# A change to a kernel

A Trainium2 kernel in raw Bass. Each change is traced through the code before it is run; then its result is given, and at the end why.

## The inputs

From the reference program:

~~~python
kernel_name = 'mk_gps_d2_gnn_r8_1495c2'
~~~

The reference program's inputs, by name, type and shape:

~~~text
x: float32 [6250, 256]
src: int32 [200000]
dst: int32 [200000]
edge_type_8: int32 [200000]
node_type_4: int32 [6250]
L0_gnn_k_linears: float32 [4, 256, 256]
L0_gnn_q_linears: float32 [4, 256, 256]
L0_gnn_v_linears: float32 [4, 256, 256]
L0_gnn_a_linears: float32 [4, 256, 256]
L0_gnn_relation_att: float32 [8, 4, 64, 64]
L0_gnn_relation_msg: float32 [8, 4, 64, 64]
L0_gnn_relation_pri: float32 [8, 4]
L0_gnn_skip: float32 [4]
L0_mix_Wqkv: float32 [1536, 256]
L0_mix_Wout: float32 [256, 512]
L0_mix_bout: float32 [256]
L0_ffn_attention_mask: float32 [8, 1, 1, 512]
L0_ffn_wr: float32 [256, 1]
L0_ffn_br: float32 [1]
L0_ffn_w1: float32 [256, 1024]
L0_ffn_b1: float32 [1024]
L0_ffn_w2: float32 [1024, 256]
L0_ffn_b2: float32 [256]
L1_gnn_W1: float32 [256, 64]
L1_gnn_b1: float32 [64]
L1_gnn_g1: float32 [64]
L1_gnn_be1: float32 [64]
L1_gnn_W2: float32 [64, 2]
L1_gnn_b2: float32 [2]
L1_gnn_g2: float32 [2]
L1_gnn_be2: float32 [2]
L1_gnn_Wd: float32 [2, 256]
L1_gnn_bd: float32 [256]
L1_mix_w_norm1: float32 [256]
L1_mix_w_qkv: float32 [256, 768]
L1_mix_w_out: float32 [256, 256]
L1_mix_b_out: float32 [256]
L1_mix_w_norm2: float32 [256]
L1_ffn_Wr: float32 [256, 8]
L1_ffn_br: float32 [8]
L1_ffn_W1: float32 [8, 256, 256]
L1_ffn_b1: float32 [8, 256]
L1_ffn_g1: float32 [8, 256]
L1_ffn_be1: float32 [8, 256]
L1_ffn_m1: float32 [8, 256]
L1_ffn_v1: float32 [8, 256]
L1_ffn_W2: float32 [8, 256, 256]
L1_ffn_b2: float32 [8, 256]
L1_ffn_g2: float32 [8, 256]
L1_ffn_be2: float32 [8, 256]
L1_ffn_m2: float32 [8, 256]
L1_ffn_v2: float32 [8, 256]
L1_ffn_Wo: float32 [8, 256, 256]
L1_ffn_bo: float32 [8, 256]
~~~

## The kernel

This version passes the check below. Parts that the changes do not touch are left out, as marked.

~~~python
from contextlib import ExitStack
import numpy as np
import concourse.bass as bass
from concourse import mybir
F32 = mybir.dt.float32
I32 = mybir.dt.int32
BF16 = mybir.dt.bfloat16
U32 = mybir.dt.uint32
ALU = mybir.AluOpType
ACT = mybir.ActivationFunctionType
AX = mybir.AxisListType
P = 128
N = 6250
# ... lines 14 to 16 left out
NP = NT * P
NB = 50
BW = 126
RB = 13
T = RB * P
G = 8
GROUPS = 208
FULL = E // P
REST = E - FULL * P
NEG = -1.0e30
R, H, DK = 8, 4, 64
C_CNT, C_LAST, C_M, C_EX, C_V = 0, 1, 2, 6, 10
CW = C_V + D
NS = 52
# ... lines 31 to 35 left out
class Chain:
    def __init__(self, eng, sem):
        self.eng, self.sem, self.n, self.base = eng, sem, 0, 0
    def done(self, ins):
        ins.then_inc(self.sem, 1)
        self.n += 1
        return ins
    def settle(self):
        self.eng.wait_ge(self.sem, self.base + self.n)
    def link(self, ins):
        self.done(ins)
        self.settle()
    def enter(self, i, per):
        self.outer, self.per = self.n, per
        self.base, self.n = i * per + self.outer, 0
    def leave(self, count):
        assert self.n == self.per, (self.n, self.per)
        self.base, self.n = 0, self.outer + count * self.per
def wait_alone(eng, gate):
    eng.sem_inc(gate, 1)
def wait_after(eng, sems, i, s, back=0, per=1, less=0):
# ... lines 57 to 60 left out
def wait_count(eng, sem, count):
    if not (isinstance(count, int) and count <= 0):
        eng.wait_ge(sem, count)
# ... lines 64 to 78 left out
def index_tables(nc, sem, bank, c, dram, src, dst, etype, ntype):
    with ExitStack() as ctx:
        def sbt(name, shape, dt=F32):
            return ctx.enter_context(nc.sbuf_tensor(name, shape, dt))
# ... lines 83 to 91 left out
        later = sbt("tiles_later", [P, NB])
# ... lines 93 to 110 left out
        mask = sbt("mask_s", [P, RB, P + 1])
        key = sbt("key", [P, RB])
        cin = sbt("cin", [P, RB])
        cols = sbt("cols_s", [P, T // G, 3, G], F32)
        ends = sbt("ends_s", [P, T // G, 2, G], F32)
# ... lines 116 to 118 left out
        of_type, tri = sbt("of_type", [P, 4]), sbt("earlier", [P, P])
        tiles_i, tiles, first_tile = sbt("tiles_i", [P, 4], I32), sbt("tiles", [P, 4]), sbt("first_tile", [P, 4])
        base, fifty = sbt("base", [P, 4]), sbt("fifty", [P, 1])
        node, at = sbt("node_no", [P, NT]), sbt("at", [P, NT])
        at_i, at_of = sbt("at_i", [P, 3, NT], I32), sbt("at_of", [P, 2, NT])
        kind_f, kind_i = sbt("kind_f", [1, NS]), sbt("kind_i", [1, NS], I32)
        valid, order_f, order_i = sbt("valid", [P, NS]), sbt("order_f", [P, 2, NS]), sbt("order_i", [P, 2, NS], I32)
        place_hot = st[:].rearrange("p b c j -> p (b c j)")[:, 0:NT * P].rearrange("p (t n) -> p t n", n=P)
        tile_hot = cols[:].rearrange("p k c g -> p (k c g)")[:, 0:NT * NS].rearrange("p (t n) -> p t n", n=NS)
        types_cleared, types_in, tri_made, types_counted, types_spread, placed, sorted_, order_ready = (
            sem(x) for x in ("types_cleared", "types_in", "tri_made", "types_counted", "types_spread", "nodes_placed",
# ... lines 130 to 132 left out
        ready, gathered, turned, copied, stored = (sem(x) for x in (
            "step_tiles_ready", "step_rows_gathered", "columns_turned", "columns_copied", "tables_stored"))
        written, low_ready = sem("tile_rows_ready"), sem("low_ready")
        inblock = sem("block_columns_ready")
        block = ctx.enter_context(nc.Block())
        @block.sync
        def _(sp):
# ... lines 140 to 142 left out
            for n, (a, off) in enumerate(((dst, 0), (dst, 1), (src, 0), (etype, 0))):
                sp.dma_start(raw[:, n, 0:12, :], a[off:off + 12 * P * P].rearrange("(b p j) -> p b j", p=P, j=P)).then_inc(loaded, 16)
                rows = FULL - 12 * P
                sp.dma_start(raw[0:rows, n, 12, :],
                             a[off + 12 * P * P:off + FULL * P].rearrange("(p j) -> p j", j=P)).then_inc(loaded, 16)
                sp.dma_start(raw[rows:rows + 1, n, 12, 0:REST - off],
                             a[FULL * P + off:E].rearrange("(a j) -> a j", a=1)).then_inc(loaded, 16)
            last = dst[0:FULL * P].rearrange("(t j) -> t j", j=P)[:, P - 1:P]
            sp.dma_start(prev_i[1:P, 0:1], last[0:P - 1, :], allow_slow_non_contiguous=True).then_inc(loaded, 16)
            for b in range(1, RB):
                rows = min(P, FULL - (b * P - 1))
                sp.dma_start(prev_i[0:rows, b:b + 1], last[b * P - 1:b * P - 1 + rows, :],
                             allow_slow_non_contiguous=True).then_inc(loaded, 16)
# ... lines 156 to 159 left out
            sp.dma_start(dram["order"].rearrange("p a n -> p (a n)"), order_i[:].rearrange("p a n -> p (a n)")).then_inc(stored, 16)
            sp.dma_start(dram["valid"], valid[:]).then_inc(stored, 16)
            sp.dma_start(dram["kinds"].unsqueeze(0), kind_i[:]).then_inc(stored, 16)
            sp.wait_ge(inblock, 1)
            sp.dma_start(dram["rel_rows"].rearrange("(b p) j -> p b j", p=P), rel[:]).then_inc(stored, 16)
# ... lines 165 to 171 stand in the diff
                         cols[:].rearrange("p k c g -> p (k c g)")).then_inc(stored, 16)
            sp.dma_start(dram["ends"].rearrange("p k c g -> p (k c g)"),
# ... lines 174 to 180 stand in the diff
            v.memset(types_i[:], 9).then_inc(types_cleared, 1)
            v.memset(raw[:, 0:2, :, :], N).then_inc(filled, 1)
            v.memset(raw[:, 2:4, :, :], 0).then_inc(filled, 1)
            v.memset(prev_i[:], -1).then_inc(filled, 1)
            v.wait_ge(types_in, 16)
            v.wait_ge(c["ready"], c["n"])
            ch.done(v.tensor_scalar(fifty[:], c["pcol"][:], float(NT), 1.0, ALU.mult, ALU.add))
            ch.link(v.tensor_copy(types[:], types_i[:]))
            ch.done(v.tensor_scalar(node[:], c["iota"][:, 0:NT], fifty[:], None, ALU.add))
            for n in range(4):
                ch.done(v.tensor_scalar(is_type[:, n, :], types[:], float(n), None, ALU.is_equal))
            ch.settle()
            ch.done(v.scalar_tensor_tensor(node[:], types[:], 4.0, node[:], ALU.is_lt, ALU.mult))
            for n in range(4):
                ch.done(v.tensor_tensor_scan(rank[:, n, :], is_type[:, n, :], c["zero"][:, 0:NT], 0.0, ALU.add, ALU.add))
            ch.settle()
            v.tensor_copy(of_type[:], rank[:, :, NT - 1]).then_inc(types_counted, 1)
            v.wait_ge(types_spread, 1)
            ch.link(v.tensor_scalar(tiles_i[:], bank[4][:, 4:8], float(P - 1), None, ALU.add))
            ch.link(v.tensor_scalar(tiles_i[:], tiles_i[:], 7, None, ALU.logical_shift_right))
            ch.link(v.tensor_copy(tiles[:], tiles_i[:]))
            ch.link(v.tensor_tensor_scan(first_tile[:], tiles[:], c["zero"][:, 0:4], 0.0, ALU.add, ALU.add))
# ... lines 203 to 221 left out
            v.tensor_tensor(tile_hot, tile_hot, node[:].unsqueeze(2).broadcast_to([P, NT, NS]), ALU.mult).then_inc(placed, 1)
# ... lines 223 to 243 left out
            v.tensor_reduce(later[:, 0:NB - 1], cmp[:].rearrange("p r b -> p b r"), AX.X, ALU.add).then_inc(counted, 1)
# ... lines 245 to 252 left out
            ch.link(v.tensor_tensor_scan(first[:], wide[:], c["zero"][:, 0:NB], 0.0, ALU.add, ALU.add))
# ... lines 254 to 277 left out
            ch.done(v.tensor_copy(slot_i[:], c["pcol"][:]))
# ... lines 279 to 319 left out
        def _(g):
            g.wait_ge(c["ready"], c["n"])
            g.affine_select(out=tri[:], in_=c["ones"][:], compare_op=ALU.is_gt, fill=0.0, base=0, pattern=[[1, P]],
                            channel_multiplier=-1).then_inc(tri_made, 1)
# ... lines 324 to 326 left out
            for b in range(RB):
                g.indirect_dma_start(out=st[:, b, :, :].rearrange("p c j -> p (c j)"), out_offset=None,
                                     in_=dram["tile_rows"],
                                     in_offset=bass.IndirectOffsetOnAxis(ap=tile_i[:, b:b + 1].bitcast(U32), axis=0)
# ... lines 331 to 353 left out
    ident = sb("ident", [P, P])
# ... lines 355 to 357 left out
    pcol = sb("pcol", [P, 1])
# ... lines 359 to 361 left out
    zero = sb("zero", [P, 512])
# ... lines 363 to 365 left out
        def _(g):
            g.memset(ident[:], 0.0).then_inc(made, 1)
            g.iota(iota_i[:], pattern=[[1, P]], base=0, channel_multiplier=0).then_inc(made, 1)
            g.iota(pcol_i[:], pattern=[[0, 1]], base=0, channel_multiplier=1).then_inc(made, 1)
            g.iota(tile_no_i[:], pattern=[[P, RB]], base=0, channel_multiplier=1).then_inc(made, 1)
            g.wait_ge(made, 4)
            g.affine_select(out=ident[:], in_=ident[:], compare_op=ALU.not_equal, fill=1.0, base=0,
                            pattern=[[-1, P]], channel_multiplier=1).then_inc(ready, 1)
        @block.vector
        def _(v):
            v.wait_ge(made, 4)
            v.tensor_copy(iota[:], iota_i[:]).then_inc(ready, 1)
            v.tensor_copy(pcol[:], pcol_i[:]).then_inc(ready, 1)
            v.tensor_copy(tile_no[:], tile_no_i[:]).then_inc(ready, 1)
            v.memset(ones[:], 1.0).then_inc(ready, 1)
            v.memset(zero[:], 0.0).then_inc(ready, 1)
    return dict(ident=ident, iota=iota, pcol=pcol, tile_no=tile_no, ones=ones, zero=zero, ready=ready, n=6)
LT = 5
def layernorm_turned(nc, sem, name, bank, c, x_dram, xt, xn_dram=None):
    with ExitStack() as ctx:
        def sbt(nm, shape, dt=F32):
            return ctx.enter_context(nc.sbuf_tensor(f"{name}_{nm}", shape, dt))
# ... lines 388 to 397 left out
        x_in, stats_made, var_ready, sd_ready, rs_ready, xn_ready, turned, taken, stored = (
            pair(n) for n in ("x_in", "stats", "var", "sd", "rs", "xn", "turned", "taken", "stored"))
        eps_ready = sem(f"{name}_eps")
        gate = sem(f"{name}_gate")
        block = ctx.enter_context(nc.Block())
        rows = x_dram.rearrange("(g t p) d -> g p t d", p=P, t=LT)
        @block.sync
        def _(sp):
            with sp.Fori(0, groups // 2) as i:
                for s in range(2):
                    sp.wait_ge(xn_ready[s], i * LT)
                    sp.dma_start(x[:, s], rows[bass.ds(i * 2 + s, 1)].rearrange("g p t d -> (g p) t d")
                                 ).then_inc(x_in[s], 16)
        @block.gpsimd
        def _(g):
            if xn_dram is not None:
                out = xn_dram.rearrange("(g t p) d -> g p t d", p=P, t=LT)
                with g.Fori(0, groups // 2) as i:
                    for s in range(2):
                        g.wait_ge(xn_ready[s], i * LT + LT)
                        g.dma_start(out[bass.ds(i * 2 + s, 1)].rearrange("g p t d -> (g p) t d"), xn[:, s]
                                    ).then_inc(stored[s], 16)
                for s in range(2):
                    g.wait_ge(stored[s], groups // 2 * 16)
# ... lines 422 to 454 left out
        def _(a):
            a.wait_ge(eps_ready, 1)
            with a.Fori(0, groups // 2) as i:
                for s in range(2):
                    a.wait_ge(var_ready[s], i * LT + LT)
                    a.wait_ge(rs_ready[s], i)
                    a.activation(sd[:, s, :], mv[:, s, :, 1], ACT.Sqrt, bias=eps[:]).then_inc(sd_ready[s], 1)
        @block.tensor
        def _(t):
            with t.Fori(0, groups // 2) as i:
                for s in range(2):
                    t.wait_ge(taken[s], i * 6)
                    for n in range(LT):
                        t.wait_ge(xn_ready[s], i * LT + n + 1)
                        for cc in range(2):
                            ins = t.transpose(bank[3 * s + n // 2][:, (n % 2) * D + cc * P:(n % 2) * D + (cc + 1) * P],
                                              xn[:, s, n, cc * P:(cc + 1) * P], c["ident"][:])
                    ins.then_inc(turned[s], 1)
# ... lines 473 to 477 left out
        def sbt(nm, shape, dt=F32):
            return ctx.enter_context(nc.sbuf_tensor(f"nt_{nm}", shape, dt))
        def sems(*names):
            return (sem(f"nt_{n}") for n in names)
        order, kinds, valid = sbt("order", [P, 2, NS], I32), sbt("kinds", [1, NS], I32), sbt("valid", [P, NS])
# ... lines 483 to 506 left out
        order_in, w_in, wm_in, zeroed, w_turned, w_made, wm_turned, wo_turned, wm_ready = sems(
            "order_in", "w_in", "wm_in", "zeroed", "w_turned", "w_made", "wm_turned", "wo_turned", "wm_ready")
# ... lines 509 to 519 left out
        q_stored, stored = ([sem(f"nt_{n}{s}") for s in range(2)] for n in ("q_stored", "stored"))
        LOADS = 6 + 1 + 8
        block = ctx.enter_context(nc.Block())
# ... lines 523 to 846 left out
def attention_edges(nc, sem, psum, bank, c, dram):
    CHUNK = 16
    with ExitStack() as ctx:
        def sbt(nm, shape, dt=F32):
            return ctx.enter_context(nc.sbuf_tensor(f"ae_{nm}", shape, dt))
# ... lines 852 to 863 left out
        fwd = sbt("fwd", [G * H, P])
        mx = sbt("max", [G * H, P])
        diff = sbt("diff", [G * H, P])
        step_sums = sbt("step_sums", [P, PACK, CW])
        blocks = step_sums[0:1].rearrange("p m n -> p (m n)")[:, 0:T // 2].bitcast(I32)
# ... lines 869 to 873 left out
        rows_in, loaded, gathered, node_hot, expanded, scored, turned = (
            slots(n) for n in ("rows_in", "loaded", "gathered", "node_hot", "expanded", "scored", "turned"))
        maxed, back, exps, weighted, edge_hot, marked = (
            slots(n) for n in ("maxed", "back", "exps", "weighted", "edge_hot", "marked"))
        multiplied, swept, edge_far = slots("multiplied"), slots("swept"), slots("edge_far")
        factors = slots("factors")
        sum_made, sum_added, sum_copied = (sem(f"ae_{n}") for n in ("sum_made", "sum_added", "sum_copied"))
        carry_stored, acc_stored, gate = sem("ae_carry_stored"), sem("ae_acc_stored"), sem("ae_gate")
        t_gate = sem("ae_tensor_gate")
        chunk_in, index_ready, col_ready = (sem(f"ae_{n}") for n in ("chunk_in", "index_ready", "col_ready"))
        block = ctx.enter_context(nc.Block())
# ... lines 885 to 995 left out
            v.tensor_scalar(less_p[:], c["pcol"][:], -1.0, None, ALU.mult).then_inc(place_ready, 1)
# ... lines 997 to 1010 left out
        def _(a):
# ... lines 1012 to 1029 left out
            def mark(i, s):
                wait_after(a, scored, i, s)
                a.wait_ge(col_ready, i * SLOTS + s + 1)
                a.activation(kv[:, s, :, KC + C_LAST], col[:, s, 1, :], ACT.Copy).then_inc(marked[s], 1)
                a.activation(kv[:, s, :, KC + C_CNT], c["ones"][:, 0:G], ACT.Copy).then_inc(marked[s], 1)
# ... lines 1035 to 1052 left out
            def columns(i, s):
# ... lines 1054 to 1057 left out
                a.activation(col[:, s], in_chunk(k, slice(1, 3)), ACT.Copy).then_inc(col_ready, 1)
            def nodes(i, s):
                wait_after(a, rows_in, i, s, per=16)
# ... lines 1061 to 1068 left out
        def _(t):
# ... lines 1070 to 1079 left out
            def turn(i, s):
# ... lines 1081 to 1083 left out
                t.transpose(bank[6][0:G * H, 0:P], sc[:, s, :], c["ident"][:]).then_inc(turned[s], 1)
            def turn_back(i, s):
# ... lines 1086 to 1090 left out
                t.transpose(bank[6][:, P:P + G * H], mx[:], c["ident"][0:G * H, 0:G * H]).then_inc(back[s], 1)
            def total(i, s):
# ... lines 1093 to 1097 left out
                for n in range(G):
# ... lines 1099 to 1101 left out
                    ins = t.matmul(bank[4 + m % 2][:, 0:CW], ohs[:, n, :], kv[:, s, n, KC:2 * D],
# ... lines 1103 to 1106 left out
            t.wait_ge(packed_ready, 1)
            in_turns(t, GROUPS, SLOTS, ((2, look_up), (0, turn), (-1, total), (0, turn_back), (2, expand)))
BIG = float(1 << 24)
TOP = NB * BW - 1
def merge_carried(nc, sem, psum, bank, c, dram):
# ... lines 1112 to 1239 stand in the diff
            return ctx.enter_context(nc.sbuf_tensor(f"aa_{nm}", shape, dt))
        def sems(*names):
            return (sem(f"aa_{n}") for n in names)
        S = 8
        order, kinds = sbt("order", [P, 2, NS], I32), sbt("kinds", [1, NS], I32)
# ... lines 1245 to 1248 left out
        rows = sbt("rows", [P, S, CW])
# ... lines 1250 to 1256 left out
        order_in, w_in, sg_ready, wa_ready, agg_ready, turned, aggt_ready, made, out_ready, zeroed = sems(
            "order_in", "w_in", "sg_ready", "wa_ready", "agg_ready", "turned", "aggt_ready", "made", "out_ready", "zeroed")
        bounded, inverted, biased, cnt_in, sd_ready, dinv_ready = sems(
            "bounded", "inverted", "biased", "cnt_in", "sd_ready", "dinv_ready")
        rows_in, xr_in, xs_in, stored = ([sem(f"aa_{n}{s}") for s in range(S)] for n in ("rows_in", "xr_in", "xs_in", "stored"))
        block = ctx.enter_context(nc.Block())
        @block.sync
        def _(sp):
# ... lines 1265 to 1270 left out
            for j in range(NS):
# ... lines 1272 to 1275 left out
                if j == S - 1:
                    sp.dma_start(cnt[:], dram["sums"].rearrange("(t p) n -> p t n", p=P)[:, :, C_CNT],
                                 allow_slow_non_contiguous=True).then_inc(cnt_in, 16)
                    sp.dma_start(x_out[N:N + P, :], c["zero"][:, 0:D]).then_inc(zeroed, 16)
                    sp.dma_start(x_out[N + P:NP, :], c["zero"][0:NP - N - P, 0:D]).then_inc(zeroed, 16)
            sp.wait_ge(zeroed, 32)
        @block.gpsimd
        def _(g):
            def gather(j):
                wait_count(g, agg_ready, j - S + 1)
                g.indirect_dma_start(out=rows[:, j % S, :], out_offset=None, in_=dram["sums"],
                                     in_offset=bass.IndirectOffsetOnAxis(ap=order[:, 0, j:j + 1].bitcast(U32), axis=0)
                                     ).then_inc(rows_in[j % S], 16)
            def store(j):
                g.wait_ge(out_ready, j + 1)
                g.indirect_dma_start(out=x_out, in_=y[:, j % S, :], in_offset=None,
                                     out_offset=bass.IndirectOffsetOnAxis(ap=order[:, 1, j:j + 1].bitcast(U32), axis=0),
                                     bounds_check=N - 1, oob_is_err=False).then_inc(stored[j % S], 16)
# ... lines 1294 to 1302 left out
        def _(a):
            a.wait_ge(w_in, 64)
            a.activation(sg[:], skip[:], ACT.Sigmoid).then_inc(sg_ready, 1)
            for j in range(NS):
                a.wait_ge(turned, j + 1)
                wait_count(a, made, j - S + 1)
                a.activation(aggt[:, j % S].rearrange("p c n -> p (c n)"), bank[j % 4][:, 0:D], ACT.Copy).then_inc(aggt_ready, 1)
            a.wait_ge(cnt_in, 16)
            a.activation(dinv[:], cnt[:], ACT.Sqrt, bias=c["ones"][:, 0:1]).then_inc(sd_ready, 1)
# ... lines 1312 to 1379 left out
def routed_ffn(nc, sem, psum, bank, c, xt, w, dram, x_in, xn_in, x_out):
# ... lines 1381 to 1383 left out
    with ExitStack() as ctx:
        def sbt(nm, shape, dt=F32):
            return ctx.enter_context(nc.sbuf_tensor(f"rf_{nm}", shape, dt))
        def sems(*names):
            return (sem(f"rf_{n}") for n in names)
# ... lines 1389 to 1391 left out
        wcol, node = sbt("wcol", [P, NT]), sbt("node", [P, NT])
# ... lines 1393 to 1396 left out
        keys = sbt("keys", [P, 2, NT])
# ... lines 1398 to 1400 left out
        tri = sbt("tri", [P, P])
        before, tot, coef, more = sbt("before", [P, NT]), sbt("tot", [P, NT]), sbt("coef", [P, NT]), sbt("more", [P, 1])
# ... lines 1403 to 1406 left out
        router_in, w1_in, w2_in, scored, dve, iota_made, tri_made = sems(
            "router_in", "w1_in", "w2_in", "scored", "dve", "iota_made", "tri_made")
# ... lines 1409 to 1413 left out
        block = ctx.enter_context(nc.Block())
# ... lines 1415 to 1430 left out
        def _(g):
            g.iota(tile_i[:], pattern=[[P, NT]], base=0, channel_multiplier=1).then_inc(iota_made, 1)
            g.affine_select(out=tri[:], in_=c["ones"][:], compare_op=ALU.is_gt, fill=0.0, base=0, pattern=[[1, P]],
                            channel_multiplier=-1).then_inc(tri_made, 1)
            for k in range(NT):
                s = k % S
                g.wait_ge(out_ready, k + 1)
                g.dma_start(x_out[k * P:(k + 1) * P, :], o[:, s, :]).then_inc(slot_out[s], 16)
            for s in range(S):
                g.wait_ge(slot_out[s], NT // S * 16)
# ... lines 1441 to 1551 left out
                ch.link(v.tensor_tensor_scan(coef[:], tot[:], c["zero"][:, 0:NT], 0.0, ALU.add, ALU.add))
# ... lines 1553 to 1603 left out
        def sbt(nm, shape, dt=F32):
            return ctx.enter_context(nc.sbuf_tensor(f"lp_{nm}", shape, dt))
# ... lines 1606 to 1619 left out
        x_in, stats_made, var_ready, sd_ready, rs_ready, xn_ready, turned, taken, stored = (
            pair(n) for n in ("x_in", "stats", "var", "sd", "rs", "xn", "turned", "taken", "stored"))
        squared, y_made, y_ready, y_stored = (pair(n) for n in ("squared", "y_made", "y_ready", "y_stored"))
        eps_ready, w_in, rms_ready, rms_done = (sem(f"lp_{n}") for n in ("eps", "w_in", "rms_ready", "rms_done"))
        gate = sem("lp_gate")
        block = ctx.enter_context(nc.Block())
        rows = x_dram.rearrange("(g t p) d -> g p t d", p=P, t=LT)
        @block.sync
        def _(sp):
            sp.dma_start(wf[:], w1.rearrange("(c p) n -> p c n", p=P)).then_inc(w_in, 16)
            def load(i, s):
                wait_after(sp, xn_ready, i, s, 2, per=LT)
                sp.dma_start(x[:, s], rows[i * 2 + s]).then_inc(x_in[s], 16)
            spelled_out(groups, 2, ((0, load),))
# ... lines 1634 to 1736 left out
        def sbt(nm, shape, dt=F32):
            return ctx.enter_context(nc.sbuf_tensor(f"g1_{nm}", shape, dt))
        def sems(*names):
            return (sem(f"g1_{n}") for n in names)
# ... lines 1741 to 1745 left out
        row = sbt("row", [P, S, G, W])
        ends = sbt("ends", [P, GROUPS, 2, G])
# ... lines 1748 to 1751 left out
        blocks = sbt("blocks", [1, T // 2], I32)
        packed_f, packed = sbt("packed_f", [1, T // G]), sbt("packed", [1, T // G], I32)
        zrow = sbt("zrow", [NP - NB * BW, W])
# ... lines 1755 to 1759 left out
        node, valid = sbt("node_i", [P, NT], I32), sbt("valid", [P, NT])
# ... lines 1761 to 1770 left out
        blocks_in, cleared, added, stored, gate = sems("blocks_in", "cleared", "added", "stored", "gate")
# ... lines 1772 to 1774 left out
        w_ready, xs_ready, projected, z_ready, v_ready, exped, pos, both, k_ready, summed = sems(
            "w_ready", "xs_ready", "projected", "z_ready", "v_ready", "exped", "pos", "both", "k_ready", "summed")
        kvd_ready, joined, kvm_ready = sems("kvd_ready", "joined", "kvm_ready")
        dens, q_ready, q_turned, qt_ready, mixed, h_ready, ss_ready, sd_ready, roots, biased, partial, scaled, o_ready = sems(
            "dens", "q_ready", "q_turned", "qt_ready", "mixed", "h_ready", "ss_ready", "sd_ready", "roots", "biased",
            "partial", "scaled", "o_ready")
        x_loaded, xn_loaded, o_stored = pair("x_loaded"), pair("xn_loaded"), pair("o_stored")
        block = ctx.enter_context(nc.Block())
# ... lines 1783 to 2042 left out
        def sbt(nm, shape, dt=F32):
            return ctx.enter_context(nc.sbuf_tensor(f"{name}_{nm}", shape, dt))
        def sems(*names):
            return (sem(f"{name}_{n}") for n in names)
# ... lines 2047 to 2049 left out
        node, valid = sbt("node_i", [P, NT], I32), sbt("valid", [P, NT])
        part, mu, sd, eps = sbt("part", [P, W]), sbt("mu", [P, W]), sbt("sd", [P, W]), sbt("eps", [P, 1])
        w_in, dve, iota_made, part_ready, mean_made, var_ready, sd_ready, out_ready, stored = sems(
            "w_in", "dve", "iota_made", "part_ready", "mean_made", "var_ready", "sd_ready", "out_ready", "stored")
        on_chip = w_next is None
        loads = 5 - 2 * on_chip + (w_next is not None)
        block = ctx.enter_context(nc.Block())
        @block.sync
        def _(sp):
            if not on_chip:
                sp.dma_start(h[:], sums_in.rearrange("(t p) n -> p t n", p=P)).then_inc(w_in, 16)
                sp.dma_start(o[:], own.rearrange("(t p) n -> p t n", p=P)).then_inc(w_in, 16)
            for n, x in enumerate(w):
                sp.dma_start(vec[:, n, :], x.unsqueeze(0).broadcast_to([P, W])).then_inc(w_in, 16)
            if w_next is not None:
                sp.dma_start(wnx[:].rearrange("p a b -> p (a b)"),
                             w_next.rearrange("a b -> (a b)").unsqueeze(0).broadcast_to([P, W * 2])).then_inc(w_in, 16)
        @block.gpsimd
        def _(g):
            g.iota(node[:], pattern=[[P, NT]], base=0, channel_multiplier=1).then_inc(iota_made, 1)
        @block.tensor
        def _(t):
            for n in range(2):
                t.wait_ge(part_ready, n + 1)
                t.matmul(bank[0][:, 0:W], c["ones"][:], part[:], start=True, stop=True).then_inc(mean_made, 1)
        @block.scalar
        def _(a):
            a.wait_ge(var_ready, 1)
            a.activation(sd[:], part[:], ACT.Sqrt, bias=eps[:]).then_inc(sd_ready, 1)
# ... lines 2079 to 2119 left out
        def sbt(nm, shape, dt=F32):
            return ctx.enter_context(nc.sbuf_tensor(f"{name}_{nm}", shape, dt))
# ... lines 2122 to 2134 left out
        x_in, added, stored = ([sem(f"{name}_{n}{s}") for s in range(3)] for n in ("x_in", "added", "stored"))
        eps_ready, w_in, gate = (sem(f"{name}_{n}") for n in ("eps", "w_in", "gate"))
        block = ctx.enter_context(nc.Block())
        rows = r_dram.rearrange("(g t p) d -> g p t d", p=P, t=LT)
        out = x_out.rearrange("(g t p) d -> g p t d", p=P, t=LT)
        @block.sync
        def _(sp):
            for n in range(2):
                sp.dma_start(vec[:, n, :], w_graph[n].unsqueeze(0).broadcast_to([P, D])).then_inc(w_in, 16)
            def load(i, s):
                k = i * 2 + s
                wait_after(sp, xn_ready, i, s, 3, per=LT)
                wait_count(sp, stored[k % 3], k // 3 * 16)
                sp.dma_start(x[:, k % 3], rows[k]).then_inc(x_in[k % 3], 16)
            spelled_out(groups, 2, ((0, load),))
        @block.gpsimd
        def _(g):
            def store(i, s):
                k = i * 2 + s
                g.wait_ge(added[k % 3], (k // 3 + 1) * 2 * LT)
                g.dma_start(out[k], x[:, k % 3]).then_inc(stored[k % 3], 16)
            spelled_out(groups, 2, ((0, store),))
            for s in range(3):
                g.wait_ge(stored[s], (groups - s + 2) // 3 * 16)
# ... lines 2159 to 2228 left out
        def sbt(nm, shape, dt=F32):
            return ctx.enter_context(nc.sbuf_tensor(f"gn_{nm}", shape, dt))
        def sems(*names):
            return (sem(f"gn_{n}") for n in names)
        ends = sbt("ends", [P, GROUPS, 2, G])
# ... lines 2234 to 2414 left out
NE = 8
EPS_EXP = 1e-3
def expert_mixture(nc, sem, psum, bank, c, xt, w, x_in, out):
    with ExitStack() as ctx:
        def sbt(nm, shape, dt=F32):
            return ctx.enter_context(nc.sbuf_tensor(f"em_{nm}", shape, dt))
        def sems(*names):
            return (sem(f"em_{n}") for n in names)
# ... lines 2423 to 2459 left out
        def _(g):
            with g.Fori(0, NI - 1) as i:
                g.wait_ge(y_added, i * 2 * NE + 2 * NE)
                g.dma_start(out[bass.ds(i * 2 * P, 2 * P), :].rearrange("(t p) d -> p t d", p=P), o[:]).then_inc(stored, 16)
            g.wait_ge(y_added, NI * 2 * NE)
            g.dma_start(out[(NT - 2) * P:N, :], o[0:ROW_LAST, 0, :]).then_inc(stored, 16)
            g.wait_ge(stored, 16 * NI)
# ... lines 2467 to 2542 left out
        def _(v):
# ... lines 2544 to 2559 left out
            v.tensor_tensor(we[:], we[:], top[:].unsqueeze(2).broadcast_to([P, NT, NE]), ALU.subtract).then_inc(centred, 1)
# ... lines 2561 to 2565 left out
            with v.Fori(0, NI) as i:
# ... lines 2567 to 2589 left out
                ch.leave(NI)
def stage(build, nc, *args):
    taken = []
    def sem(name):
        taken.append(nc.alloc_semaphore(name=name))
        return taken[-1]
# ... lines 2596 to 2599 left out
def graph_network(nc, args, out):
    def scratch(name, shape, dt=F32):
        return nc.dram_tensor(name, shape, dt).ap()
    L0 = {k[3:]: v for k, v in args.items() if k.startswith("L0_")}
    L1 = {k[3:]: v for k, v in args.items() if k.startswith("L1_")}
    gnn0, mix0, ffn0 = ({k[4:]: v for k, v in L0.items() if k.startswith(g)} for g in ("gnn_", "mix_", "ffn_"))
# ... lines 2606 to 2612 stand in the diff
        kinds=scratch("tile_types", (NS,), I32), x_sorted=scratch("x_sorted", (NS * P, D)),
        xt_kept=scratch("xt_kept", (P, 2, NS * P)), low=scratch("source_places", (T, P), BF16), pair_sums=scratch("pair_sums", (T, P)),
        narrow=scratch("narrow_sums", (2, NP)))
    x1, x2, x3 = (scratch(f"x{n + 1}", (NP, D)) for n in range(3))
    xn1, xn2 = scratch("xn1", (NP, D)), scratch("xn2", (NP, D))
    r3, y1, s1 = scratch("r3", (NP, D)), scratch("y1", (NP, HID)), scratch("s1", (NP, HID))
    with ExitStack() as ctx:
        def sb(name, shape, dt=F32):
            return ctx.enter_context(nc.sbuf_tensor(name, shape, dt))
        psum = ctx.enter_context(nc.psum_tensor("psum", [P, 8, 512], F32))
        bank = [psum[:, b, :] for b in range(8)]
# ... lines 2624 to 2628 left out
        stage(node_tables, nc, psum, bank, c, dram, args["x"], dict(
# ... lines 2630 to 2664 left out
~~~

## The check

Each version is built for the chip and then run in the instruction-level simulator with its race detector on. The run must end, and the outputs must be finite and agree with the reference within bounds. A version can fail by a data race, a semaphore race, a deadlock, NaN or inf, wrong values, a read of memory that it has not written, or a refusal by the build. The simulator fills memory that was never written with NaN and refuses most reads of bytes that still belong to an earlier tile.

## Change 1, to the kernel above

~~~diff
--- before.py
+++ after.py
@@ -165,7 +165,8 @@
             for b in range(RB):
                 sp.dma_start(dram["mask"][b * P:(b + 1) * P, :, :],
                              mask[:, b, :].unsqueeze(1).broadcast_to([P, H, P + 1])).then_inc(stored, 16)
-            sp.dma_start(dram["keys"].rearrange("(b p) -> p b", p=P), key[:], allow_slow_non_contiguous=True).then_inc(stored, 16)
+            sp.dma_start(dram["keys"][0:T].rearrange("(b p) -> p b", p=P), key[:], allow_slow_non_contiguous=True).then_inc(stored, 16)
+            sp.dma_start(dram["keys"][T:T + P].unsqueeze(0), c["zero"][0:1, 0:P]).then_inc(stored, 16)
             sp.dma_start(dram["blocks"].rearrange("(b p) -> p b", p=P), blk_i[:], allow_slow_non_contiguous=True).then_inc(stored, 16)
             sp.wait_ge(copied, RB)
             sp.dma_start(dram["cols"].rearrange("p k c g -> p (k c g)"),
@@ -174,7 +175,7 @@
                          ends[:].rearrange("p k c g -> p (k c g)")).then_inc(stored, 16)
             sp.wait_ge(low_ready, 1)
             sp.dma_start(dram["low"].rearrange("(b p) j -> p b j", p=P), low[:]).then_inc(stored, 16)
-            sp.wait_ge(stored, 16 * (9 + RB))
+            sp.wait_ge(stored, 16 * (10 + RB))
         @block.vector
         def _(v):
             ch = Chain(v, dve)
@@ -1112,128 +1113,154 @@
     with ExitStack() as ctx:
         def sbt(nm, shape, dt=F32):
             return ctx.enter_context(nc.sbuf_tensor(f"mc_{nm}", shape, dt))
-        row = sbt("row", [P, CW])
-        keyc, keyr = sbt("keyc", [P, 1]), sbt("keyr", [P, P])
-        eq, pen, tri, up = sbt("eq", [P, P]), sbt("pen", [P, P]), sbt("tri", [P, P]), sbt("up", [P, P])
-        later, valid, gi_f, si_f = sbt("later", [P, 1]), sbt("valid", [P, 1]), sbt("gi_f", [P, 1]), sbt("si_f", [P, 1])
-        gi, si = sbt("gi", [P, 1], I32), sbt("si", [P, 1], I32)
-        off, meff, mt, x4 = sbt("off", [P, 1]), sbt("meff", [P, H]), sbt("mt", [H, P]), sbt("x4", [P, H, P])
-        ms, dw, w = sbt("ms", [P, H]), sbt("dw", [P, H]), sbt("w", [P, H])
-        node, mm, mn = sbt("node", [P, CW]), sbt("mm", [P, H]), sbt("mn", [P, H])
-        dab, ab, add = sbt("dab", [P, 2, H]), sbt("ab", [P, 2, H]), sbt("add", [P, CW])
+        def sems(*names):
+            return (sem(f"mc_{n}") for n in names)
+        rows, node, tot = sbt("rows", [P, RB, CW]), sbt("node", [P, RB, CW]), sbt("tot", [P, RB, CW])
+        keyc, keyn, keyr = sbt("keyc", [P, RB]), sbt("keyn", [P, RB]), sbt("keyr", [P, T])
+        key4, ends = sbt("key4", [H, T]), sbt("ends", [H, T + 1])
+        fwd, mx = sbt("fwd", [H, T]), sbt("max", [H, T])
+        eq, chain_hot = sbt("eq", [P, RB, P]), sbt("chain_hot", [P, RB, P])
+        valid, more, gi_f, si_f = (sbt(n, [P, RB]) for n in ("valid", "more", "gi_f", "si_f"))
+        gi, si = sbt("gi", [P, RB], I32), sbt("si", [P, RB], I32)
+        final_p, before = sbt("final_p", [P, 1]), sbt("before", [P, RB])
+        off, off_n = sbt("off", [P, RB]), sbt("off_n", [P, RB])
+        meff, ms, dw, w = (sbt(n, [P, RB, H]) for n in ("meff", "ms", "dw", "w"))
+        mm, mn = sbt("mm", [P, RB, H]), sbt("mn", [P, RB, H])
+        dab, ab = sbt("dab", [P, 2, RB, H]), sbt("ab", [P, 2, RB, H])
         zrow = sbt("zrow", [NP - NB * BW, CW])
-        (rows_in, keys_in, zeroed, zstored, dve, indexed, node_in, merged, scattered, tri_made) = (
-            sem(f"mc_{n}") for n in ("rows_in", "keys_in", "zeroed", "zstored", "dve", "indexed", "node_in", "merged",
-                                     "scattered", "tri_made"))
-        m_ready, m_turned, mt_ready, m_spread, dw_ready, w_ready, scaled, added, dab_ready, ab_ready = (
-            sem(f"mc_{n}") for n in ("m_ready", "m_turned", "mt_ready", "m_spread", "dw_ready", "w_ready", "scaled",
-                                     "added", "dab_ready", "ab_ready"))
-        gate = sem("mc_gate")
+        keys_in, next_in, spread_in, four_in, zeroed, zstored, dve, indexed, node_in = sems(
+            "keys_in", "next_in", "spread_in", "four_in", "zeroed", "zstored", "dve", "indexed", "node_in")
+        m_ready, m_turned, swept, m_back, dw_ready, w_ready, scaled, hots_ready = sems(
+            "m_ready", "m_turned", "swept", "m_back", "dw_ready", "w_ready", "scaled", "hots_ready")
+        dab_ready, ab_ready, added, kept, merged, scattered = sems(
+            "dab_ready", "ab_ready", "added", "kept", "merged", "scattered")
+        CUTS = (0, 4, 8, RB)
+        rows_in = [sem(f"mc_rows_in{n}") for n in range(3)]
         block = ctx.enter_context(nc.Block())
         assert T == GROUPS * G
+        def heads(x, a, b):
+            return x[:, a:b, C_V:CW].rearrange("p b (h d) -> p b h d", h=H)
+        def over_heads(x, a, b):
+            return x[:, a:b].unsqueeze(3).broadcast_to([P, b - a, H, DK])
         @block.sync
         def _(sp):
+            sp.dma_start(keyc[:], dram["keys"][0:T].rearrange("(b p) -> p b", p=P), allow_slow_non_contiguous=True).then_inc(keys_in, 16)
+            sp.dma_start(key4[:], dram["keys"][0:T].unsqueeze(0).broadcast_to([H, T])).then_inc(four_in, 16)
+            for n in range(3):
+                a, b = CUTS[n], CUTS[n + 1]
+                sp.dma_start(rows[:, a:b], dram["carry"][a * P:b * P, :].rearrange("(b p) n -> p b n", p=P)).then_inc(rows_in[n], 16)
+            sp.dma_start(keyn[:], dram["keys"][1:T + 1].rearrange("(b p) -> p b", p=P), allow_slow_non_contiguous=True).then_inc(next_in, 16)
+            sp.dma_start(keyr[:], dram["keys"][0:T].unsqueeze(0).broadcast_to([P, T])).then_inc(spread_in, 16)
             sp.wait_ge(zeroed, 1)
             sp.dma_start(dram["sums"][NB * BW:NP, :], zrow[:]).then_inc(zstored, 16)
             sp.wait_ge(zstored, 16)
-            with sp.Fori(0, RB) as b:
-                sp.wait_ge(merged, b)
-                sp.dma_start(row[:], dram["carry"][bass.ds(b * P, P), :]).then_inc(rows_in, 16)
-                sp.dma_start(keyc[:], dram["keys"][bass.ds(b * P, P)].unsqueeze(1), allow_slow_non_contiguous=True
-                             ).then_inc(keys_in, 16)
-                sp.dma_start(keyr[:], dram["keys"][bass.ds(b * P, P)].unsqueeze(0).broadcast_to([P, P])
-                             ).then_inc(keys_in, 16)
         @block.gpsimd
         def _(g):
-            g.memset(pen[:], 1.0).then_inc(tri_made, 1)
-            g.wait_ge(tri_made, 1)
-            g.affine_select(out=tri[:], in_=pen[:], compare_op=ALU.is_gt, fill=0.0, base=0, pattern=[[1, P]],
-                            channel_multiplier=-1).then_inc(tri_made, 1)
-            g.memset(zrow[:], 0.0).then_inc(zeroed, 1)
-            with g.Fori(0, RB) as b:
-                g.wait_ge(indexed, b + 1)
-                g.wait_ge(scattered, b * 16)
-                wait_alone(g, gate)
-                g.indirect_dma_start(out=node[:], out_offset=None, in_=dram["sums"],
-                                     in_offset=bass.IndirectOffsetOnAxis(ap=gi[:].bitcast(U32), axis=0)).then_inc(node_in, 16)
-                g.wait_ge(merged, b + 1)
-                wait_alone(g, gate)
-                g.indirect_dma_start(out=dram["sums"], in_=add[:], in_offset=None,
-                                     out_offset=bass.IndirectOffsetOnAxis(ap=si[:].bitcast(U32), axis=0),
-                                     bounds_check=TOP, oob_is_err=False).then_inc(scattered, 16)
+            g.wait_ge(indexed, 1)
+            for b in range(RB):
+                g.indirect_dma_start(out=node[:, b, :], out_offset=None, in_=dram["sums"],
+                                     in_offset=bass.IndirectOffsetOnAxis(ap=gi[:, b:b + 1].bitcast(U32), axis=0)).then_inc(node_in, 16)
+            for n in range(3):
+                g.wait_ge(merged, n + 1)
+                for b in range(CUTS[n], CUTS[n + 1]):
+                    g.indirect_dma_start(out=dram["sums"], in_=node[:, b, :], in_offset=None,
+                                         out_offset=bass.IndirectOffsetOnAxis(ap=si[:, b:b + 1].bitcast(U32), axis=0),
+                                         bounds_check=TOP, oob_is_err=False).then_inc(scattered, 16)
             g.wait_ge(scattered, RB * 16)
+        @block.scalar
+        def _(a):
+            a.wait_ge(dw_ready, 1)
+            a.activation(w[:], dw[:], ACT.Exp).then_inc(w_ready, 1)
+            a.wait_ge(dab_ready, 2)
+            a.activation(ab[:], dab[:], ACT.Exp).then_inc(ab_ready, 1)
+            for b in range(RB):
+                a.wait_ge(added, b + 1)
+                a.activation(tot[:, b, :], bank[5 + b % 2][:, 0:CW], ACT.Copy).then_inc(kept, 1)
         @block.vector
         def _(v):
             ch = Chain(v, dve)
-            v.wait_ge(tri_made, 2)
-            with v.Fori(0, RB) as b:
-                ch.enter(b, 23)
-                v.wait_ge(keys_in, b * 32 + 32)
-                v.wait_ge(scattered, b * 16)
-                ch.done(v.tensor_scalar(eq[:], keyr[:], keyc[:], None, ALU.is_equal))
-                ch.link(v.tensor_scalar(valid[:], keyc[:], 0.0, None, ALU.is_ge))
-                ch.done(v.tensor_scalar(pen[:], eq[:], -1.0, -NEG, ALU.add, ALU.mult))
-                ch.done(v.tensor_tensor(up[:], eq[:], tri[:], ALU.mult))
-                ch.done(v.scalar_tensor_tensor(gi_f[:], keyc[:], float(-TOP), valid[:], ALU.add, ALU.mult))
-                ch.link(v.tensor_scalar(si_f[:], valid[:], -BIG, BIG, ALU.mult, ALU.add))
-                ch.done(v.tensor_scalar(gi[:], gi_f[:], float(TOP), None, ALU.add))
-                ch.link(v.tensor_reduce(later[:], up[:], AX.X, ALU.max))
-                ch.link(v.scalar_tensor_tensor(si_f[:], later[:], BIG, si_f[:], ALU.mult, ALU.max))
-                v.tensor_scalar(si[:], si_f[:], keyc[:], 0.0, ALU.add, ALU.max).then_inc(indexed, 1)
-                v.wait_ge(rows_in, b * 16 + 16)
-                ch.link(v.tensor_scalar(off[:], row[:, C_LAST:C_LAST + 1], -1.0, -NEG, ALU.add, ALU.mult))
-                v.tensor_scalar(meff[:], row[:, C_M:C_EX], off[:], None, ALU.add).then_inc(m_ready, 1)
-                v.wait_ge(m_turned, b + 1)
-                v.tensor_copy(mt[:], bank[0][0:H, 0:P]).then_inc(mt_ready, 1)
-                v.wait_ge(m_spread, b + 1)
-                ch.link(v.tensor_tensor(x4[:], bank[1].rearrange("p (h n) -> p h n", h=H),
-                                        pen[:].unsqueeze(1).broadcast_to([P, H, P]), ALU.add))
-                ch.link(v.tensor_reduce(ms[:], x4[:], AX.X, ALU.max))
-                v.wait_ge(m_ready, b + 1)
-                v.tensor_tensor(dw[:], meff[:], ms[:], ALU.subtract).then_inc(dw_ready, 1)
-                v.wait_ge(w_ready, b + 1)
-                v.tensor_tensor(row[:, C_EX:C_V], row[:, C_EX:C_V], w[:], ALU.mult).then_inc(scaled, 1)
-                rv = row[:, C_V:CW].rearrange("p (h d) -> p h d", h=H)
-                v.tensor_tensor(rv, rv, w[:].unsqueeze(2).broadcast_to([P, H, DK]), ALU.mult).then_inc(scaled, 1)
-                v.wait_ge(node_in, b * 16 + 16)
-                ch.link(v.tensor_scalar(off[:], node[:, C_LAST:C_LAST + 1], -1.0, -NEG, ALU.add, ALU.mult))
-                ch.link(v.tensor_scalar(mm[:], node[:, C_M:C_EX], off[:], None, ALU.add))
-                ch.link(v.tensor_tensor(mn[:], mm[:], ms[:], ALU.max))
-                ch.done(v.tensor_copy(node[:, C_M:C_EX], mn[:]))
-                v.tensor_tensor(dab[:, 0, :], mm[:], mn[:], ALU.subtract).then_inc(dab_ready, 1)
-                v.tensor_tensor(dab[:, 1, :], ms[:], mn[:], ALU.subtract).then_inc(dab_ready, 1)
-                v.wait_ge(ab_ready, b + 1)
-                v.wait_ge(added, b + 1)
-                nv, av = (x[:, C_V:CW].rearrange("p (h d) -> p h d", h=H) for x in (node, add))
-                sv = bank[2][:, C_V:CW].rearrange("p (h d) -> p h d", h=H)
-                ch.done(v.tensor_tensor(node[:, C_EX:C_V], node[:, C_EX:C_V], ab[:, 0, :], ALU.mult))
-                ch.done(v.tensor_tensor(nv, nv, ab[:, 0, :].unsqueeze(2).broadcast_to([P, H, DK]), ALU.mult))
-                ch.done(v.tensor_tensor(add[:, C_EX:C_V], bank[2][:, C_EX:C_V], ab[:, 1, :], ALU.mult))
-                ch.done(v.tensor_tensor(av, sv, ab[:, 1, :].unsqueeze(2).broadcast_to([P, H, DK]), ALU.mult))
-                ch.done(v.tensor_copy(add[:, C_CNT:C_CNT + 1], bank[2][:, C_CNT:C_CNT + 1]))
-                ch.link(v.memset(add[:, C_LAST:C_EX], 0.0))
-                ch.link(v.tensor_tensor(add[:], add[:], node[:], ALU.add))
-                v.tensor_scalar(add[:, C_LAST:C_LAST + 1], add[:, C_LAST:C_LAST + 1], 1.0, None, ALU.min).then_inc(merged, 1)
-                ch.leave(RB)
-        @block.scalar
-        def _(a):
-            with a.Fori(0, RB) as b:
-                a.wait_ge(dw_ready, b + 1)
-                a.activation(w[:], dw[:], ACT.Exp).then_inc(w_ready, 1)
-                a.wait_ge(dab_ready, b * 2 + 2)
-                a.activation(ab[:], dab[:], ACT.Exp).then_inc(ab_ready, 1)
+            v.wait_ge(keys_in, 16)
+            ch.done(v.tensor_scalar(final_p[:], c["pcol"][:], float(P - 1), None, ALU.is_equal))
+            ch.link(v.tensor_scalar(valid[:], keyc[:], 0.0, None, ALU.is_ge))
+            ch.link(v.scalar_tensor_tensor(gi_f[:], keyc[:], float(-TOP), valid[:], ALU.add, ALU.mult))
+            v.tensor_scalar(gi[:], gi_f[:], float(TOP), None, ALU.add).then_inc(indexed, 1)
+            v.wait_ge(four_in, 16)
+            ch.done(v.memset(ends[:, 0:1], NEG))
+            ch.done(v.memset(ends[:, T:T + 1], NEG))
+            ch.link(v.tensor_tensor(ends[:, 1:T], key4[:, 1:T], key4[:, 0:T - 1], ALU.not_equal))
+            ch.done(v.tensor_scalar(ends[:, 1:T], ends[:, 1:T], NEG, None, ALU.mult))
+            for n in range(3):
+                a, b = CUTS[n], CUTS[n + 1]
+                v.wait_ge(rows_in[n], 16)
+                ch.link(v.tensor_scalar(off[:, a:b], rows[:, a:b, C_LAST], -1.0, -NEG, ALU.add, ALU.mult))
+                v.tensor_tensor(meff[:, a:b], rows[:, a:b, C_M:C_EX], off[:, a:b].unsqueeze(2).broadcast_to([P, b - a, H]), ALU.add
+                                ).then_inc(m_ready, 1)
+            v.wait_ge(next_in, 16)
+            ch.done(v.tensor_scalar(si_f[:], valid[:], -BIG, BIG, ALU.mult, ALU.add))
+            ch.link(v.tensor_tensor(more[:], keyc[:], keyn[:], ALU.is_equal))
+            ch.link(v.scalar_tensor_tensor(si_f[:], more[:], BIG, si_f[:], ALU.mult, ALU.max))
+            ch.link(v.tensor_tensor(si_f[:], si_f[:], keyc[:], ALU.add))
+            ch.done(v.tensor_scalar(si[:], si_f[:], 0.0, None, ALU.max))
+            ch.done(v.tensor_scalar(before[:], keyc[:], 7.0, final_p[:], ALU.add, ALU.mult))
+            ch.settle()
+            ch.link(v.tensor_scalar(before[:], before[:], -7.0, None, ALU.add))
+            v.wait_ge(m_turned, RB)
+            all4 = psum[0:H].rearrange("p b n -> p (b n)")[:, 0:T]
+            ch.link(v.tensor_tensor_scan(fwd[:], ends[:, 0:T], all4, NEG, ALU.add, ALU.max))
+            v.tensor_tensor_scan(mx[:, ::-1], ends[:, 1:T + 1][:, ::-1], fwd[:, ::-1], NEG, ALU.add, ALU.max).then_inc(swept, 1)
+            v.wait_ge(spread_in, 16)
+            for b in range(RB):
+                r = keyr[:, b * P:(b + 1) * P]
+                ins = v.tensor_scalar(eq[:, b, :], r, keyc[:, b:b + 1], None, ALU.is_equal)
+                if b:
+                    ch.done(ins)
+                    ins = v.tensor_scalar(chain_hot[:, b, :], r, before[:, b - 1:b], None, ALU.is_equal)
+                ins.then_inc(hots_ready, 1)
+            v.wait_ge(m_back, 1)
+            ch.link(v.tensor_copy(ms[:].rearrange("p b h -> p (b h)"), bank[4][:, 0:RB * H]))
+            v.tensor_tensor(dw[:], meff[:], ms[:], ALU.subtract).then_inc(dw_ready, 1)
+            v.wait_ge(w_ready, 1)
+            for n in range(3):
+                a, b = CUTS[n], CUTS[n + 1]
+                ch.link(v.tensor_tensor(rows[:, a:b, C_EX:C_V], rows[:, a:b, C_EX:C_V], w[:, a:b], ALU.mult))
+                v.tensor_tensor(heads(rows, a, b), heads(rows, a, b), over_heads(w, a, b), ALU.mult).then_inc(scaled, 1)
+            v.wait_ge(node_in, RB * 16)
+            ch.link(v.tensor_scalar(off_n[:], node[:, :, C_LAST], -1.0, -NEG, ALU.add, ALU.mult))
+            ch.link(v.tensor_tensor(mm[:], node[:, :, C_M:C_EX], off_n[:].unsqueeze(2).broadcast_to([P, RB, H]), ALU.add))
+            ch.link(v.tensor_tensor(mn[:], mm[:], ms[:], ALU.max))
+            v.tensor_tensor(dab[:, 0], mm[:], mn[:], ALU.subtract).then_inc(dab_ready, 1)
+            v.tensor_tensor(dab[:, 1], ms[:], mn[:], ALU.subtract).then_inc(dab_ready, 1)
+            v.wait_ge(ab_ready, 1)
+            for n in range(3):
+                a, b = CUTS[n], CUTS[n + 1]
+                ch.done(v.tensor_tensor(heads(node, a, b), heads(node, a, b), over_heads(ab[:, 0], a, b), ALU.mult))
+                ch.done(v.tensor_tensor(node[:, a:b, C_EX:C_V], node[:, a:b, C_EX:C_V], ab[:, 0, a:b], ALU.mult))
+                v.wait_ge(kept, b)
+                ch.done(v.tensor_tensor(heads(rows, a, b), heads(tot, a, b), over_heads(ab[:, 1], a, b), ALU.mult))
+                ch.done(v.tensor_tensor(rows[:, a:b, C_EX:C_V], tot[:, a:b, C_EX:C_V], ab[:, 1, a:b], ALU.mult))
+                ch.done(v.tensor_tensor(node[:, a:b, C_CNT], node[:, a:b, C_CNT], tot[:, a:b, C_CNT], ALU.add))
+                ch.settle()
+                v.tensor_tensor(node[:, a:b, C_EX:CW], node[:, a:b, C_EX:CW], rows[:, a:b, C_EX:CW], ALU.add).then_inc(merged, 1)
         @block.tensor
         def _(t):
-            with t.Fori(0, RB) as b:
-                t.wait_ge(m_ready, b + 1)
-                t.transpose(bank[0][0:H, 0:P], meff[:], c["ident"][:]).then_inc(m_turned, 1)
-                t.wait_ge(mt_ready, b + 1)
-                for h in range(H):
-                    ins = t.matmul(bank[1][:, h * P:(h + 1) * P], c["ident"][0:H, h:h + 1].broadcast_to([H, P]), mt[:],
-                                   start=True, stop=True)
-                ins.then_inc(m_spread, 1)
-                t.wait_ge(scaled, b * 2 + 2)
-                t.matmul(bank[2][:, 0:CW], eq[:], row[:], start=True, stop=True).then_inc(added, 1)
+            for b in range(RB):
+                n = sum(b >= x for x in CUTS[1:3])
+                t.wait_ge(m_ready, n + 1)
+                t.transpose(bank[b // 4][0:H, b % 4 * P:(b % 4 + 1) * P], meff[:, b, :], c["ident"][:]).then_inc(m_turned, 1)
+            t.wait_ge(swept, 1)
+            for b in range(RB):
+                ins = t.transpose(bank[4][:, b * H:(b + 1) * H], mx[:, b * P:(b + 1) * P], c["ident"][0:H, 0:H])
+            ins.then_inc(m_back, 1)
+            for b in range(RB):
+                n = sum(b >= x for x in CUTS[1:3])
+                t.wait_ge(hots_ready, b + 1)
+                t.wait_ge(scaled, n + 1)
+                wait_count(t, kept, b - 1)
+                ins = t.matmul(bank[5 + b % 2][:, 0:CW], eq[:, b, :], rows[:, b, :], start=True, stop=b == 0)
+                if b:
+                    t.wait_ge(kept, b)
+                    ins = t.matmul(bank[5 + b % 2][:, 0:CW], chain_hot[:, b, :], tot[:, b - 1, :], start=False, stop=True)
+                ins.then_inc(added, 1)
 def after_attention(nc, sem, psum, bank, c, wmix, w, dram, x_out, dinv):
     with ExitStack() as ctx:
         def sbt(nm, shape, dt=F32):
@@ -2606,7 +2633,7 @@
     gnn1, mix1, ffn1 = ({k[4:]: v for k, v in L1.items() if k.startswith(g)} for g in ("gnn_", "mix_", "ffn_"))
     dram = dict(
         tile_rows=scratch("tile_rows", (T, 5 * P)), rel_rows=scratch("rel_rows", (T, P)),
-        mask=scratch("run_ends", (T, H, P + 1)), keys=scratch("carry_keys", (T,)), blocks=scratch("step_blocks", (T,), I32),
+        mask=scratch("run_ends", (T, H, P + 1)), keys=scratch("carry_keys", (T + P,)), blocks=scratch("step_blocks", (T,), I32),
         cols=scratch("edge_columns", (P, T // G, 3, G)), ends=scratch("edge_ends", (P, T // G, 2, G)), table=scratch("edge_table", (R * N, 2 * D)),
         q=scratch("queries", (NP, D)), sums=scratch("node_sums", (NP, CW)), carry=scratch("carried", (T, CW)),
         order=scratch("node_order", (P, 2, NS), I32), valid=scratch("valid_nodes", (P, NS)),
~~~

### Trace

1. Hunks in order.
- Index stage, sync: `keys` is stored to `[0:T]`, and a new store of `c["zero"][0:1, 0:P]` fills `[T:T+P]`.
- Final wait on `stored`: 9+RB becomes 10+RB.
- `merge_carried` is rewritten. The per-block loop goes; all 13 blocks are held at once in `rows`, `node` and `tot`. Two scans run over `psum` banks 0-3, bank 4 takes the turned-back maxima, and banks 5/6 take the sums.
- Its semaphores are `keys_in`, `next_in`, `spread_in`, `four_in`, `zeroed`, `zstored`, `indexed`, `node_in`, `m_ready`, `m_turned`, `swept`, `m_back`, `dw_ready`, `w_ready`, `scaled`, `hots_ready`, `dab_ready`, `ab_ready`, `added`, `kept`, `merged`, `scattered`, and three `rows_in`.
- `keys` scratch grows from T to T+P.

2. `stored` count. The stores are order, valid, kinds, rel_rows, RB masks, keys, pad, blocks, cols, ends and low. Without the masks that is 10, so 10+13=23 and the wait is 16*23. It matches. The pad reaches entry T=1664, which `keyn` reads as its last element through `[1:T+1]`; the scratch holds 1792. `c["zero"]` is written by the vector engine, and the printed `sp.wait_ge(inblock, 1)` stands before the pad store. The printed vector stream does wait for `c["ready"]` before producing its results.

3. Forward maxima. Block b's transpose goes to `bank[b // 4]`, columns `b % 4 * P`: b=0 is bank 0 column 0, b=7 is bank 1 column 384, b=12 is bank 3 column 0. `all4` takes 0..1663, which is 3*512+128, so exactly those columns. Vector waits `m_turned` ≥ 13. The tensor waits on `m_ready` are 1 for b=0..3, 2 for b=4..7 and 3 for b=8..12, agreeing with `CUTS`. The scan has one PSUM input and one SBUF input, within the limit of one tensor input from PSUM that the Trainium skill's page "PSUM — Partial Sum Buffer" states for VectorE.

4. `ends` arithmetic. Both end columns are NEG and the interior is 0 or NEG after the in-place multiply. Initial NEG plus NEG is -2e30, finite. The in-place multiply is a `done`, and later links settle on it before the first scan. `fwd` is linked before the reverse scan. Closed.

5. Is `eq[:, b]` ordered before the matmul, given that for b ≥ 1 only the following `chain_hot` write increments `hots_ready`? The `eq` write is `ch.done`. After the loop, `ch.link(v.tensor_copy(ms...` settles on every chained instruction, and only later does `.then_inc(scaled, 1)` happen. Tensor waits `scaled` ≥ n+1 as well, so all the `eq` writes are covered through that wait.

6. Banks 5/6. At b=0 the wait count is -1, so it is skipped. At b=1 it is 0, bank 6 is written, then `kept` ≥ 1 precedes the read of `tot[:, 0]`. At b=2 `kept` ≥ 1 frees bank 5. At b=12 `kept` ≥ 11 frees bank 5 from b=10, then `kept` ≥ 12 precedes the chain matmul. Scalar copies b-1 after `added` ≥ b, from the other bank. No cycle and no shared bank: closed.

7. Index values. An invalid key gives BIG-1 in `si`, above `TOP`=6299, so it is skipped; `gi` becomes `TOP`. `before` is -7 outside partition 127, matching no key of -1 or more. Whether equal keys are always contiguous depends on the left-out lines that make `key`; that stays open.

8. Gathers and scatters. Gathers wait for `indexed`; 13 of them reach 208 on `node_in`, and vector waits 13*16=208. All merging follows that wait, so every gather ends before the first scatter. The final `scattered` wait is 208 likewise. Both waits take the full total, as the Trainium skill's page "DMA: Bandwidth & Descriptors" requires of DMA completion counts.

9. Removed instructions and their waits. The old gpsimd stream held `g.memset(zrow[:], 0.0).then_inc(zeroed, 1)`, and that line is removed. The sync stream still has `sp.wait_ge(zeroed, 1)` followed by the store from `zrow[:]`. Does any new line write `zrow` or raise `zeroed`?
- gpsimd: starts at `g.wait_ge(indexed, 1)`, then the gathers incrementing `node_in`, then the scatters incrementing `scattered`. No memset.
- scalar: increments `w_ready`, `ab_ready`, `kept`.
- vector: its two memsets address `ends[:, 0:1]` and `ends[:, T:T + 1]`; its increments go to `dve`, `indexed`, `m_ready`, `swept`, `hots_ready`, `dw_ready`, `scaled`, `dab_ready`, `merged`.
- tensor: `m_turned`, `m_back`, `added`.
- sync: `four_in`, `keys_in`, `rows_in`, `next_in`, `spread_in`, `zstored`.

No instruction increments `zeroed`. The whole function body is in the diff, so there is no hidden line inside it.

10. Consequence. `zeroed` is a semaphore created by this stage's `sem(...)`, with value 0 and no producer. Sync issues its loads, including `keyr` with `spread_in`, before the wait. The other four engines can therefore run to their ends: all their waits are met by steps 3 to 8. Sync then stands at `zeroed` ≥ 1 with 0 for ever. The `zrow` store never issues, so the unwritten SBUF bytes are never read; the hang comes first.

11. Remaining suspicion. The zero store to `sums[NB*BW:NP]` is no longer ahead of the gathers, but it never starts, and gathered rows stop at `TOP` = NB*BW-1, below its range. It cannot come before the hang.

12. Weighing. The open point (key contiguity) is a possibility resting on unseen lines. The missing producer of `zeroed` holds on every schedule and blocks the sync engine in `merge_carried`, before outputs exist. The forecast is a run that cannot end: a deadlock on `sp.wait_ge(zeroed, 1)`.

Verdict before the run: it deadlocks (chance of passing: 3 in 100).

### Result

The version deadlocked.

~~~text
DeadlockException: Deadlock detected!
simulate(): machine quiescent with 5 timeline(s) still parked — deadlock:
  The program has branches, so an instruction said to be still to come may never run.
  Core 0: SP is stuck at I-14518 (DMACopy, kernel.py:1155): mc_zeroed (Sem106) is 0 and must be >= 1. Nothing found on this core adds to it under that name.
  Core 0: PL is stuck at I-14885 (EventSemaphore, just after kernel.py:1166): barrier_Pool_Activation_PE_DVE_SP_gather (Sem96) is 3 and must be >= 4. SP I-14882 (Drain, just after kernel.py:1155) would add 1, but comes 2 instructions after I-14518, where SP is stuck; 128 more instructions would add to it.
  Core 0: PE is stuck at I-14879 (EventSemaphore, just after kernel.py:1262): barrier_Pool_Activation_PE_DVE_SP_release (Sem97) is 0 and must be >= 1. PL I-14886 (EventSemaphore) would add 4, but comes 1 instruction after I-14885, where PL is stuck; 32 more instructions would add to it.
  Core 0: DVE is stuck at I-14881 (EventSemaphore, just after kernel.py:1243): barrier_Pool_Activation_PE_DVE_SP_release (Sem97) is 0 and must be >= 1. PL I-14886 (EventSemaphore) would add 4, but comes 1 instruction after I-14885, where PL is stuck; 32 more instructions would add to it.
  Core 0: ACT is stuck at I-14877 (EventSemaphore, just after kernel.py:1178): barrier_Pool_Activation_PE_DVE_SP_release (Sem97) is 0 and must be >= 1. PL I-14886 (EventSemaphore) would add 4, but comes 1 instruction after I-14885, where PL is stuck; 32 more instructions would add to it.
~~~

## Trying a fix

Steps 9 and 10 already found this fault. SP is stuck at I-14518, where mc_zeroed (Sem106) is 0 and must be >= 1; PL, PE, DVE and ACT only stand in the closing barrier. The repair restores the lost gpsimd memset of `zrow` with its increment, because the store still needs those zeros.

~~~diff
--- before.py
+++ after.py
@@ -1157,4 +1157,5 @@
         @block.gpsimd
         def _(g):
+            g.memset(zrow[:], 0.0).then_inc(zeroed, 1)
             g.wait_ge(indexed, 1)
             for b in range(RB):
~~~

The memset stands before every gpsimd wait, so `zeroed` reaches 1, SP stores initialized zeros and enters the barrier. No buffer or semaphore is added. The store to `sums[NB*BW:NP]` is now unordered with the gathers and scatters, but their rows stop at `TOP`, one below its range. What remains is a detector that takes a gather for the whole tensor, or wrong values if equal keys are not contiguous. Both seem less likely than a pass. Chance of passing: 89 in 100.

The patched version passed the check.

The run confirms that with the memset back `zeroed` gets its increment and all outputs agree; the patched version was not run on a chip. The patch cures the fault and gives up no part of the change or its overlap. The forecast's "their rows stop at `TOP`" is held for the scatters by `bounds_check=TOP`, but for the gathers it rests on the left-out lines that make `key`.

## Why change 1 failed

A wait needs an increment that can reach it; the code and the message both give this rule. Before the change the gpsimd stream held the memset of `zrow`, which wrote the bytes and raised `zeroed` together. Restoring only the increment would have left `zrow` unwritten (not run). A chip would hang too: the Trainium skill's page "Debugging Trainium Hangs" names unsatisfiable semaphore waits as a usual cause of kernel hangs.

The trace in hindsight. The forecast of the trace was right. Steps 9 and 10 decided it, and both hold. The list of semaphores in step 1 leaves out `dve`, which step 9 names. Step 1 is also wrong that both scans run over PSUM banks 0-3: only the forward scan reads `all4` there, and the reverse scan reads `ends` and `fwd`, both in SBUF. Neither slip touches the verdict. The recounts hold: 10+13=23 stores, 3*512+128=1664 columns, 13*16=208 for `node_in` and `scattered`, and `kept` ≥ 11 freeing bank 5 at b=12.

Step 7 rests partly on left-out lines, for the contents of `key`. The deadlock does not settle the contents of `key`. The patched version keeps those lines and passes the check. It also keeps the order doubted in step 11, where the stored rows start at NB*BW; the gathered rows end at `TOP`, and the ranges are disjoint, as long as no valid key exceeds `TOP`, which rests on the left-out lines that make `key`.

To carry over. When an engine's stream is rewritten, list every semaphore that any engine's code still waits on, and find the instructions that can bring each one to the count waited for; a removed memset can take both the data and the signal with it.
